# A change to a kernel

A Trainium2 kernel in raw Bass. Each change is traced through the code before it is run; then its result is given, and at the end why.

## The inputs

From the reference program:

~~~python
kernel_name = 'mk_xattn_seq_d2_seqx_r8_0c1eec'
~~~

The reference program's inputs, by name, type and shape:

~~~text
x: float32 [4, 256, 256]
ctx_2048: float32 [4, 1601, 256]
mask_Bx1xSxS2_ff0: float32 [4, 1, 256, 1601]
L0_xattn_Wq: float32 [256, 256]
L0_xattn_bq: float32 [256]
L0_xattn_Wk: float32 [256, 64]
L0_xattn_bk: float32 [64]
L0_xattn_Wv: float32 [256, 64]
L0_xattn_bv: float32 [64]
L0_xattn_Wo: float32 [256, 256]
L0_xattn_bo: float32 [256]
L0_xattn_gamma: float32 [256]
L0_xattn_beta: float32 [256]
L1_xattn_ln1_w: float32 [256]
L1_xattn_ln1_b: float32 [256]
L1_xattn_ln2_w: float32 [256]
L1_xattn_ln2_b: float32 [256]
L1_xattn_maa_x: float32 [256]
L1_xattn_maa_w: float32 [256]
L1_xattn_maa_k: float32 [256]
L1_xattn_maa_v: float32 [256]
L1_xattn_maa_r: float32 [256]
L1_xattn_maa_g: float32 [256]
L1_xattn_maa_w1: float32 [256, 160]
L1_xattn_maa_w2: float32 [5, 32, 256]
L1_xattn_time_decay: float32 [256]
L1_xattn_decay_w1: float32 [256, 64]
L1_xattn_decay_w2: float32 [64, 256]
L1_xattn_faaaa: float32 [32, 8, 1]
L1_xattn_Wr: float32 [256, 256]
L1_xattn_Wk: float32 [256, 256]
L1_xattn_Wv: float32 [256, 256]
L1_xattn_Wg: float32 [256, 256]
L1_xattn_Wo: float32 [256, 256]
L1_xattn_gn_w: float32 [256]
L1_xattn_gn_b: float32 [256]
L1_xattn_fmaa_k: float32 [256]
L1_xattn_fmaa_r: float32 [256]
L1_xattn_fWk: float32 [256, 256]
L1_xattn_fWr: float32 [256, 256]
L1_xattn_fWv: float32 [256, 256]
~~~

## The kernel

This version passes the check below. Parts that the changes do not touch are left out, as marked.

~~~python
from contextlib import ExitStack
import concourse.bass as bass
from concourse import mybir
ALU = mybir.AluOpType
ACT = mybir.ActivationFunctionType
AX = mybir.AxisListType
F32 = mybir.dt.float32
BF16 = mybir.dt.bfloat16
I32 = mybir.dt.int32
P = 128
B, L, C = 4, 256, 256
S = 1601
NH, KVH, HD = 32, 8, 8
GROUPS = NH // KVH
LT = L // P
CT = C // P
ST = -(-S // P)
SLAST = S - (ST - 1) * P
UNITS = KVH // 2
UH = 2 * GROUPS
SPLIT = 64
TERMS = 6
BANK = 512
SCALE = HD ** -0.5
NEG = -3.0e38
EPS0, EPS1 = 1e-6, 1e-5
Q_PART = (0, 0, 1, 1, 0, 2)
K_PART = (0, 1, 0, 1, 2, 0)
# ... lines 29 to 35 stand in the diff
E_PER_UNIT = E_PER_TILE * ST
E_PER_BATCH = E_PER_UNIT * UNITS
CTX_ROUNDS, KV_ROUNDS = -(-ST // 2), -(-ST // 4)
PREP = ([("ctxT", n, "act") for n in range(CTX_ROUNDS)] + [("xT", 0, "act"), ("q", 0, "dve")]
        + [("kv", n, "dve") for n in range(KV_ROUNDS)])
for _u in range(UNITS):
    PREP += [("qT", _u, "act"), ("kT", 2 * _u, "act"), ("kT", 2 * _u + 1, "dve")]
PREP_ACT = sum(r[2] == "act" for r in PREP)
PREP_DVE = len(PREP) - PREP_ACT
BEFORE_UNITS = len(PREP) - 3 * UNITS
def emptied(n):
    return sum(r[2] == "act" for r in PREP[:n]), sum(r[2] == "dve" for r in PREP[:n])
def count(batch, per_batch, n):
    reg, more = batch
    return more * per_batch + n if reg is None else reg * per_batch + (more * per_batch + n)
MIXES, DM, DD = 5, 32, 64
TURNED = ("Wk", "Wv", "Wr", "Wg", "Wo", "fWk", "fWr", "fWv")
VECTORS = ("ln1_w", "ln1_b", "ln2_w", "ln2_b", "maa_x", "maa_w", "maa_k", "maa_v", "maa_r", "maa_g",
           "time_decay", "faaaa", "gn_w", "gn_b", "fmaa_k", "fmaa_r")
LEAD, TURN = 4, 2
UNIT_LENGTH = 32
EXP_AT, VALUES_AT = (0.05, 0.1, 0.35, 0.55), 0.35
AHEAD = LEAD + 2
def order():
    tile = UNIT_LENGTH / ST
    items = []
    def add(at, *item):
        items.append((at, item))
    for g in range(UNITS + 2):
        for n in range(A_PER_UNIT):
            add(UNIT_LENGTH * g + n * UNIT_LENGTH / A_PER_UNIT, "max", g // UNITS, g % UNITS, n)
        if g <= UNITS:
            add(UNIT_LENGTH * (g + 1) + TURN - 0.9, "turn", g // UNITS, g % UNITS, 0)
    start, end = UNIT_LENGTH + AHEAD, UNIT_LENGTH * (UNITS + 1) + AHEAD
    for u in range(UNITS):
        after = UNIT_LENGTH * (u + 1) + LEAD
        for t in range(ST):
            for j in range(E_PER_TILE):
                add(after + tile * (t + EXP_AT[j]) + 0.1, "exp", 0, u, (t, j))
            if t:
                add(after + tile * (t + VALUES_AT), "values", 0, u, t - 1)
        add(after + UNIT_LENGTH + 0.05, "values", 0, u, ST - 1)
        add(after + UNIT_LENGTH + 0.06, "copy", 0, u, 0)
        add(after + UNIT_LENGTH + (2 * tile if u < UNITS - 1 else 1.5), "normal", 0, u, 0)
    def turned(at, batch, u):
        for k in range(3):
            add(at + 2 * k + 0.5, "prep", batch, 0, BEFORE_UNITS + 3 * u + k)
        add(at + 5.5, "v_copy", batch, u, 0)
    turned(start + 1, 0, UNITS - 1)
    at = start + 14
# ... lines 86 to 98 left out
    after = UNIT_LENGTH * UNITS
    for lt in range(LT):
# ... lines 101 to 131 left out
def build(nc, a, out):
    with ExitStack() as whole:
        def sb(name, shape, dt):
            return whole.enter_context(nc.sbuf_tensor(name, shape, dt))
        def sem(name):
            return whole.enter_context(nc.semaphore(name))
        held = {
# ... lines 139 to 151 left out
            "s0": sb("s0", [P, CT, B, HD], F32),
# ... lines 153 to 158 left out
def load_second_part(eng, held, loads_in, a):
# ... lines 160 to 173 left out
    for b in range(B):
        pairs.append((held["state_nat"][2 * b:2 * b + 2, :], a["ctx"][b, 0:2, :]))
        pairs.append((held["s0"][:, :, b, :],
# ... lines 177 to 183 left out
    for shape in ([HD, NH // 2, HD],
                  [HD, NH // 2, HD],
                  [NH // 2, HD],
                  [NH // 2, HD],
                  [1]):
        size = 1
        for n in shape:
            size *= n
        view = place[:, at:at + size]
        if len(shape) == 3:
            view = view.rearrange("p (t h s) -> p t h s", t=shape[0], h=shape[1])
        elif len(shape) == 2:
            view = view.rearrange("p (h s) -> p h s", h=shape[0])
        selectors.append(view)
        at += size
    return selectors
def attention(nc, sem, held, loads_in, a):
    x, ctx_in, mask, Wq, bq, Wk, bk, Wv, bv = (a[n] for n in ("x", "ctx", "mask", "Wq", "bq", "Wk0", "bk", "Wv0", "bv"))
    ident_f, o_nat = held["ident_f"], held["o_nat"]
    with ExitStack() as here:
        def sb(name, shape, dt):
            return here.enter_context(nc.sbuf_tensor(name, shape, dt))
        def psum(name, shape, dt):
            return here.enter_context(nc.psum_tensor(name, shape, dt))
        ident_b = sb("ident_b", [P, P], BF16)
        wq = sb("wq", [P, CT, C], F32)
        wkv = sb("wkv", [P, CT, 2 * KVH * HD], F32)
        bq_row = sb("bq_row", [P, C], F32)
        bkv_row = sb("bkv_row", [P, 2 * KVH * HD], F32)
        ones_col = sb("ones_col", [P, 1], F32)
        x_bat = sb("x_bat", [P, LT, C], F32)
        ctx_nat = held["ctx_nat"]
        ctx_t = sb("ctx_t", [P, CT, ST * P], F32)
        mask_max = sb("mask_max", [P, LT, S], F32)
        mask_exp = sb("mask_exp", [P, LT, S], F32)
        mask_abs = sb("mask_abs", [P, S], BF16)
        mask_sum = sb("mask_sum", [P, LT], F32)
        mask_any = sb("mask_any", [P, LT], F32)
        mask_flag = sb("mask_flag", [1, 1], I32)
        x_t = sb("x_t", [P, CT, L], F32)
        q_f = sb("q_f", [P, LT * C], F32)
        q_rest = sb("q_rest", [P, LT * C], F32)
        q_aug = sb("q_aug", [P, LT, NH, SPLIT], BF16)
        k_f = sb("k_f", [P, ST, KVH * HD], F32)
        k_rest = sb("k_rest", [P, ST * KVH * HD], F32)
        k_aug = sb("k_aug", [P, ST, KVH, SPLIT], BF16)
        v_f = sb("v_f", [P, ST, KVH * HD], F32)
        v_aug = sb("v_aug", [P, ST, KVH, 32], F32)
        q_t = sb("q_t", [P, UNITS, 2, GROUPS, L], BF16)
        k_t = sb("k_t", [P, UNITS, ST * P], BF16)
        max_part = sb("max_part", [P, LT, 2, GROUPS, CHUNKS_PER_ROW], F32)
        zeros = sb("zeros", [P, LT, 2, GROUPS], F32)
        neg_max = sb("neg_max", [P, LT, 2, GROUPS], F32)
        max_rest = sb("max_rest", [P, 2, LT, 2, GROUPS], F32)
        max_split = sb("max_split", [P, LT, 2, 3, GROUPS], BF16)
        max_t = sb("max_t", [24, L], BF16)
        probs = sb("probs", [P, 2, E_PER_TILE, BANK], F32)
# ... lines 241 to 247 stand in the diff
            return (ST * u + t) % 2
        def block_of(aug, term):
            return aug.rearrange("p t h c -> p (t h) c")[:, :, term * HD:(term + 1) * HD]
        def operand(what, i, src):
            src_b = src.bitcast(BF16)
            if what == "qT":
                return [(q_t[SPLIT * half:SPLIT * (half + 1), i, half].rearrange("p h l -> p (h l)"),
                         src_b[SPLIT * half:SPLIT * (half + 1), :]) for half in range(2)]
# ... lines 256 to 262 stand in the diff
        mask_exp_loaded = sem("mask_exp_loaded")
        v_copied = sem("v_copied")
        const_ready = sem("const_ready")
        bias_in = sem("bias_in")
        prep_full = sem("prep_full")
        prep_act = sem("prep_act")
        prep_dve = sem("prep_dve")
        operands_clear = sem("operands_clear")
        q_split = sem("q_split")
        k_split = sem("k_split")
        q_copied = sem("q_copied")
        k_copied = sem("k_copied")
        mask_summed = [sem(f"mask_summed{lt}") for lt in range(LT)]
        mask_counted = sem("mask_counted")
        mask_anyed = sem("mask_anyed")
        mask_flagged = sem("mask_flagged")
        max_full = sem("max_full")
        max_seen = sem("max_seen")
        flag_seen = sem("flag_seen")
        max_done = sem("max_done")
        max_ready = sem("max_ready")
        max_turned = sem("max_turned")
        max_copied = sem("max_copied")
        max_placed = sem("max_placed")
        sc_full = sem("sc_full")
        exp_done = sem("exp_done")
        pv_done = sem("pv_done")
        pv_copied = sem("pv_copied")
        o_turned = sem("o_turned")
        o_summed = sem("o_summed")
        bias_scaled = sem("bias_scaled")
        o_done = sem("o_done")
        o_free = sem("o_free")
        pool_step = sem("pool_step")
        selector_step = sem("selector_step")
        POOL_START, MAX_STEPS = 5, 5
        POOL_PER_BATCH = UNITS * MAX_STEPS
        with nc.Block() as block:
            @block.sync
            def _(sp):
                sp.dma_start(wkv[:, :, 0:KVH * HD], Wk.rearrange("(t p) n -> p t n", p=P)).then_inc(weights_in, 16)
                sp.dma_start(wkv[:, :, KVH * HD:], Wv.rearrange("(t p) n -> p t n", p=P)).then_inc(weights_in, 16)
                sp.dma_start(wq[:], Wq.rearrange("(t p) n -> p t n", p=P)).then_inc(weights_in, 16)
                sp.sem_inc(max_placed, 16)
                def load_context(b):
                    sp.dma_start(x_bat[:], x[b, :, :].rearrange("(t p) c -> p t c", p=P)).then_inc(ctx_loaded, 16)
                    sp.dma_start(ctx_nat[:, 0:ST - 1, :],
                                 ctx_in[b, 0:(ST - 1) * P, :].rearrange("(t p) c -> p t c", p=P)).then_inc(ctx_loaded, 16)
                    sp.dma_start(ctx_nat[0:SLAST, ST - 1, :], ctx_in[b, (ST - 1) * P:S, :]).then_inc(ctx_loaded, 16)
                def load_mask(b, lt):
                    sp.dma_start(mask_max[:, lt, :], mask[b, 0, lt * P:(lt + 1) * P, :]).then_inc(mask_loaded[lt], 16)
                def load_mask_exp(b):
                    sp.dma_start(mask_exp[:], mask[b, 0, :, :].rearrange("(t p) s -> p t s", p=P)).then_inc(mask_exp_loaded, 16)
                def place_maxima(batch, u):
                    sp.wait_ge(max_copied, count(batch, UNITS, u + 1))
                    for half in range(2):
                        row = SPLIT * half + TERMS * HD
                        sp.dma_start(q_t[row:row + 3, u, half, :, :], max_t[12 * half:12 * half + 12, :]).then_inc(max_placed, 16)
# ... lines 321 to 326 left out
                with sp.Fori(0, B - 1) as b:
                    sp.wait_ge(prep_act, b * PREP_ACT + (CTX_ROUNDS + 1))
                    load_context(b + 1)
                    for u in range(1, UNITS):
                        if u == UNITS - 1:
                            sp.wait_ge(max_done, b * A_PER_BATCH + (A_PER_BATCH - A_PER_UNIT // 2 + MAX_BUFFERS - 1))
# ... lines 333 to 335 left out
                    sp.wait_ge(max_done, b * A_PER_BATCH + (A_PER_BATCH + MAX_BUFFERS - 1))
# ... lines 337 to 340 left out
                    sp.wait_ge(sc_full, b * E_PER_BATCH + E_PER_BATCH)
# ... lines 342 to 415 left out
            def _(pe):
                pe.sem_inc(pv_done, 2)
                pe.sem_inc(o_turned, 1)
                pe.sem_inc(max_turned, 1)
                pe.wait_ge(const_ready, 1)
                pe.wait_ge(weights_in, 48)
                def prep(batch, n, ahead):
# ... lines 423 to 427 left out
                        else:
                            out = ring[n % 4]
# ... lines 430 to 437 left out
                                pe.wait_ge(ctx_loaded, count(batch, 48, 48))
                            for t in range(2 * i, min(2 * i + 2, ST)):
                                r = rows_of(t)
                                for j in range(CT):
                                    at = (2 * (t % 2) + j) * P
                                    mm = pe.transpose(out[:, at:at + r], ctx_nat[0:r, t, j * P:(j + 1) * P], ident_f[0:r, 0:r])
                        elif what == "xT":
                            for lt in range(LT):
                                for j in range(CT):
                                    mm = pe.transpose(out[:, j * L + lt * P:j * L + (lt + 1) * P],
                                                      x_bat[:, lt, j * P:(j + 1) * P], ident_f[:])
                        elif what == "q":
                            pe.wait_ge(prep_act, count(batch, PREP_ACT, CTX_ROUNDS + 1))
                            for lt in range(LT):
                                for j in range(CT):
                                    mm = pe.matmul(out[:, lt * C:(lt + 1) * C], x_t[:, j, lt * P:(lt + 1) * P], wq[:, j, :],
                                                   start=(j == 0), stop=(j == CT - 1))
                        elif what == "kv":
                            for t in range(4 * i, min(4 * i + 4, ST)):
                                r = rows_of(t)
                                for j in range(CT):
                                    mm = pe.matmul(out[0:r, (t % 4) * P:(t % 4 + 1) * P], ctx_t[:, j, t * P:t * P + r],
                                                   wkv[:, j, :], start=(j == 0), stop=(j == CT - 1))
                        elif what == "qT":
                            if i == 0:
                                pe.wait_ge(q_split, count(batch, 5, 5))
                                pe.wait_ge(q_copied, count(batch, 1, 1))
                            for hh in range(GROUPS):
                                for lt in range(LT):
                                    pair = q_aug[:, lt, UH * i + 2 * hh:UH * i + 2 * hh + 2, :].rearrange("p h c -> p (h c)")
                                    at = hh * L + lt * P
                                    mm = pe.transpose(out_b[:, at:at + P], pair, ident_b[:])
                        else:
                            if i == 0:
                                pe.wait_ge(k_split, count(batch, 5, 5))
                                pe.wait_ge(k_copied, count(batch, 1, 1))
                            for t in range(8 * (i % 2), min(8 * (i % 2) + 8, ST)):
                                r = rows_of(t) + rows_of(t) % 2
                                at = (t % 8) * P
                                mm = pe.transpose(out_b[:, at:at + r],
                                                  k_aug[0:r, t, i - i % 2:i - i % 2 + 2, :].rearrange("p h c -> p (h c)"), ident_b[0:r, 0:r])
                        mm.then_inc(prep_full, 1)
                def row_max(batch, u, n, first):
                    row, k = divmod(n, CHUNKS_PER_ROW)
                    lt, half, hh = row // UH, row // GROUPS % 2, row % GROUPS
                    a = A_PER_UNIT * u + n
                    if n == 0:
                        by_act, by_dve = emptied(BEFORE_UNITS + 3 * (u + 1))
                        pe.wait_ge(prep_act, count(batch, PREP_ACT, by_act))
                        pe.wait_ge(prep_dve, count(batch, PREP_DVE, by_dve))
# ... lines 488 to 497 stand in the diff
                    pe.wait_ge(pool_step, count(batch, POOL_PER_BATCH, POOL_START + MAX_STEPS * (u + 1)))
                    side_bank_free()
                    side_user[0] = ("turn", batch, u)
                    for lt in range(LT):
                        mm = pe.transpose(p_side[0:24, :].bitcast(BF16)[:, lt * P:(lt + 1) * P],
                                          max_split[:, lt].rearrange("p a k h -> p (a k h)"), ident_b[:])
                    mm.then_inc(max_turned, 1)
                def scores(batch, u, t, j, masked):
                    e = E_PER_UNIT * u + E_PER_TILE * t + j
                    half, r = j // 2, rows_of(t)
                    heads = slice(2 * (j % 2), 2 * (j % 2) + 2)
                    if t == 0 and j == 0:
# ... lines 510 to 517 stand in the diff
                            for lt in range(LT):
                                at = h * L + lt * P
                                mm = pe.matmul(out[:, at:at + P], mask_exp[:, lt, t * P:t * P + r], ident_f[:],
                                               start=False, stop=(lt == LT - 1 and h == 1))
# ... lines 522 to 528 stand in the diff
                    for j in range(4):
                        mm = pe.matmul(p_pv[32 * j:32 * j + 32, :], v_aug[0:r, t, 2 * u + j // 2, :], probs[0:r, t_buf(u, t), j, :],
                                       start=(t == 0), stop=(t == ST - 1), tile_position=(0, 32 * j))
                    mm.then_inc(pv_done, 1)
                def turn_output(batch, u):
                    pe.wait_ge(pv_copied, count(batch, UNITS, u + 2))
                    side_bank_free()
                    side_user[0] = ("normal", batch, u)
                    for lt in range(LT):
                        for e in range(2):
                            k = 2 * lt + e
                            mm = pe.transpose(p_side[:, k * P:(k + 1) * P], pv_sb[:, e * L + lt * P:e * L + (lt + 1) * P], ident_f[:])
                    mm.then_inc(o_turned, 1)
                def count_mask(batch):
                    pe.wait_ge(mask_anyed, count(batch, 1, 1))
                    side_bank_free()
                    side_user[0] = ("mask_count", batch, 0)
                    for lt in range(LT):
                        mm = pe.matmul(p_side[0:1, 0:1], mask_any[:, lt:lt + 1], ones_col[:], start=(lt == 0), stop=(lt == LT - 1))
                    mm.then_inc(mask_counted, 1)
                side_user = [None]
                def side_bank_free():
                    if side_user[0] is None:
                        return
                    kind, batch, n = side_user[0]
                    if kind == "prep":
                        if PREP[n][2] == "act":
                            pe.wait_ge(prep_act, count(batch, PREP_ACT, emptied(n + 1)[0]))
                        else:
                            pe.wait_ge(prep_dve, count(batch, PREP_DVE, emptied(n + 1)[1]))
                    elif kind == "mask_count":
                        pe.wait_ge(mask_flagged, count(batch, 1, 1))
                    elif kind == "turn":
                        pe.wait_ge(max_copied, count(batch, UNITS, n + 1))
                    elif kind == "normal":
                        pe.wait_ge(o_done, count(batch, UNITS, n + 2))
                    else:
                        pe.wait_ge(max_copied, count(batch, UNITS, 1))
                        pe.wait_ge(o_done, count(batch, UNITS, 1))
                def walk(items, reg, masked, more=0, first=False):
                    side_user[0] = None if first else ("step", (reg, more), 0)
                    for kind, batch, u, n in items:
                        batch = (reg, more + batch)
                        if kind == "max":
                            row_max(batch, u, n, first)
                        elif kind == "exp":
                            scores(batch, u, *n, masked)
                        elif kind == "values":
                            values(batch, u, n)
                        elif kind == "turn":
                            turn_maxima(batch, u)
                        elif kind == "normal":
                            turn_output(batch, u)
                        elif kind == "prep":
                            prep(batch, n, not first or n >= BEFORE_UNITS + 3)
                        elif kind == "mask_count":
                            count_mask(batch)
                def by_mask(items, reg, more=0):
                    pe.wait_ge(mask_flagged, count((reg, more), 1, 1))
                    pe.sem_inc(flag_seen, 1)
                    flag = pe.value_load(mask_flag[0:1, 0:1])
                    with pe.If(flag > 0):
                        walk(items, reg, True, more)
                    with pe.Else():
                        walk(items, reg, False, more)
                walk(FIRST_STEP, None, False, first=True)
                with pe.Fori(0, B - 1) as b:
                    by_mask(STEP, b)
                by_mask(LAST_STEP, None, B - 1)
            @block.scalar
            def _(act):
# ... lines 600 to 606 stand in the diff
                    for term, part in enumerate(parts):
                        first = parts.index(part)
                        if term != first:
                            act.wait_ge(split, count(batch, 5, 2 * part + 1))
                            last = act.activation(block_of(aug, term), block_of(aug, first), ACT.Copy)
                    last.then_inc(copied, 1)
                def prep(batch, n, ahead):
                    what, i, who = PREP[n]
                    if who != "act":
                        return
                    act.wait_ge(prep_full, count(batch, len(PREP), n + 1))
                    src = p_side[:] if ahead else ring[n % 4]
                    if what == "ctxT":
                        tiles = min(2, ST - 2 * i)
                        w = rows_of(2 * i)
                        ins = act.activation(
                            ctx_t[:, :, 2 * i * P:(2 * i + tiles) * P].rearrange("p j (t s) -> p t j s", s=P)[:, :, :, 0:w],
                            src[:, 0:tiles * CT * P].rearrange("p (t j s) -> p t j s", j=CT, s=P)[:, :, :, 0:w], ACT.Copy)
                    elif what == "xT":
                        ins = act.activation(x_t[:].rearrange("p j l -> p (j l)"), src, ACT.Copy)
                    else:
                        for to, of in operand(what, i, src):
                            ins = act.activation(to, of, ACT.Copy)
                    ins.then_inc(prep_act, 1)
                def exponential(batch, u, t, j):
                    r, e = rows_of(t), E_PER_UNIT * u + E_PER_TILE * t + j
# ... lines 633 to 639 stand in the diff
                        if kind == "exp":
                            exponential(batch, u, *n)
                        elif kind == "turn":
                            act.wait_ge(max_turned, count(batch, UNITS, u + 2))
                            act.wait_ge(max_placed, count(batch, 32 * UNITS, 32 * u + 16))
                            act.activation(max_t[:], p_side[0:24, :].bitcast(BF16)[:, 0:L], ACT.Copy).then_inc(max_copied, 1)
                        elif kind == "copy":
                            act.wait_ge(pv_done, count(batch, UNITS * ST, ST * (u + 1) + 2))
                            act.wait_ge(o_turned, count(batch, UNITS, u + 1))
                            act.activation(pv_sb[:], p_pv[:], ACT.Copy).then_inc(pv_copied, 1)
                        elif kind == "prep":
                            prep(batch, n, not first or n >= BEFORE_UNITS + 3)
                        elif kind == "copy_terms":
                            copy_terms(batch, u)
                        elif kind == "mask_sum":
                            act.wait_ge(mask_loaded[u], count(batch, 16, 16))
                            if not (first and u == 0):
                                act.wait_ge(mask_summed[1 - u], count(batch, 1, u))
                            act.activation(mask_abs[:], mask_max[:, u, :], ACT.Abs, accum_out=mask_sum[:, u:u + 1])\
                                .then_inc(mask_summed[u], 1)
                walk(FIRST_STEP, None, first=True)
                with act.Fori(0, B - 1) as b:
                    walk(STEP, b)
                walk(LAST_STEP, None, B - 1)
            @block.vector
            def _(dve):
                dve.sem_inc(max_done, MAX_BUFFERS - 1)
                dve.sem_inc(o_done, 1)
                dve.memset(q_aug[:], 0.0).then_inc(operands_clear, 1)
                dve.memset(k_aug[:], 0.0).then_inc(operands_clear, 1)
                dve.memset(k_f[:], 0.0).then_inc(operands_clear, 1)
                dve.memset(q_t[:], 0.0).then_inc(operands_clear, 1)
                dve.wait_ge(operands_clear, 4)
                dve.memset(k_aug[:, :, :, TERMS * HD:TERMS * HD + 3], 1.0).then_inc(operands_clear, 1)
                dve.wait_ge(const_ready, 1)
                dve.wait_ge(operands_clear, 5)
                dve.wait_ge(bias_in, 48)
                dve.tensor_scalar(bq_row[:], bq_row[:], SCALE, None, ALU.mult).then_inc(bias_scaled, 1)
                dve.wait_ge(bias_scaled, 1)
                def split(batch, which, step):
                    full, rest, aug, parts, done = (
                        (q_f[:], q_rest, q_aug[:], Q_PART, q_split),
                        (k_f[:].rearrange("p t n -> p (t n)"), k_rest, k_aug[:], K_PART, k_split))[which]
                    def left(k):
                        value = full if k == 0 else rest[:]
                        return value.rearrange("p (h d) -> p h d", d=HD)
                    k = step // 2
                    part = block_of(aug, parts.index(k))
                    if step:
                        dve.wait_ge(done, count(batch, 5, step))
                    else:
                        dve.wait_ge(prep_dve, count(batch, PREP_DVE, 1 + KV_ROUNDS if which else 1))
                    if step % 2 == 0:
                        dve.tensor_copy(part, left(k)).then_inc(done, 1)
                    else:
                        dve.tensor_tensor(left(k + 1), left(k), part, ALU.subtract).then_inc(done, 1)
                def prep(batch, n, ahead):
                    what, i, who = PREP[n]
                    if who != "dve":
                        return
                    dve.wait_ge(prep_full, count(batch, len(PREP), n + 1))
                    src = p_side[:] if ahead else ring[n % 4]
                    if what == "q":
                        for lt in range(LT):
                            for half in range(2):
                                def cols(ap, order):
                                    return ap.rearrange(order, u=UNITS, half=2, h=GROUPS)
                                ins = dve.scalar_tensor_tensor(
                                    out=cols(q_f[:, lt * C:(lt + 1) * C], "p (u h half d) -> p u h half d")[:, :, :, half, :],
                                    in0=cols(src[:, lt * C:(lt + 1) * C], "p (u half h d) -> p u half h d")[:, :, half, :, :],
                                    scalar=SCALE, in1=cols(bq_row[:], "p (u half h d) -> p u half h d")[:, :, half, :, :],
                                    op0=ALU.mult, op1=ALU.add)
                    elif what == "kT":
                        for to, of in operand(what, i, src):
                            ins = dve.tensor_copy(to, of)
                    else:
                        if i == 0 and ahead:
                            dve.wait_ge(v_copied, count(batch, UNITS, 0))
                        tiles, r, w = min(4, ST - 4 * i), rows_of(4 * i), KVH * HD
                        both = src[0:r, 0:tiles * P].rearrange("p (t n) -> p t n", n=P)
                        bias = bkv_row[0:r, :].unsqueeze(1).to_broadcast([r, tiles, P])
                        dve.tensor_tensor(k_f[0:r, 4 * i:4 * i + tiles, :], both[:, :, 0:w], bias[:, :, 0:w], ALU.add)
                        ins = dve.tensor_tensor(v_f[0:r, 4 * i:4 * i + tiles, :], both[:, :, w:], bias[:, :, w:], ALU.add)
                    ins.then_inc(prep_dve, 1)
                def row_max(batch, u, n, first):
                    row, k = divmod(n, CHUNKS_PER_ROW)
                    lt, half, hh = row // UH, row // GROUPS % 2, row % GROUPS
                    lo, hi = CHUNK_EDGES[k], CHUNK_EDGES[k + 1]
                    if u == 0 and n in (0, A_PER_UNIT // 2):
                        dve.wait_ge(mask_loaded[lt], count(batch, 16, 16))
                    if n == 0 and not (first and u == 0):
# ... lines 731 to 737 stand in the diff
                        dve.wait_ge(max_done, count(batch, A_PER_BATCH, A_PER_UNIT * (u + 1) + MAX_BUFFERS - 1))
                        dve.wait_ge(pool_step, count(batch, POOL_PER_BATCH, POOL_START + MAX_STEPS * u))
                        dve.tensor_reduce(neg_max[:], max_part[:], AX.X, ALU.max, negate=True).then_inc(max_ready, 1)
                def normal(batch, u):
                    dve.wait_ge(o_turned, count(batch, UNITS, u + 2))
                    turned = p_side[:].rearrange("p (t e j c) -> p t e j c", t=LT, e=2, j=4)
                    dve.reciprocal(row_sum[:].rearrange("p t e j -> p (t e) j"),
                                   p_side[:].rearrange("p (k j c) -> p k j c", k=4, j=4)[:, :, :, HD]).then_inc(o_summed, 1)
                    dve.wait_ge(o_summed, count(batch, UNITS, u + 1))
                    reg, more = batch
                    for lt in range(LT):
                        ins = dve.tensor_tensor(
                            o_nat[:, more if reg is None else reg, lt, UH * HD * u:UH * HD * (u + 1)].rearrange("p (j e d) -> p e j d", e=2, d=HD),
                            turned[:, lt, :, :, 0:HD],
                            row_sum[:, lt].unsqueeze(3).to_broadcast([P, 2, 4, HD]), ALU.mult)
                    ins.then_inc(o_done, 1)
                def walk(items, reg, more=0, first=False):
                    for kind, batch, u, n in items:
                        batch = (reg, more + batch)
                        if kind == "max":
                            row_max(batch, u, n, first)
                        elif kind == "normal":
                            normal(batch, u)
                        elif kind == "prep":
                            prep(batch, n, not first or n >= BEFORE_UNITS + 3)
                        elif kind == "split":
                            split(batch, u, n)
                        elif kind == "mask_any":
                            for lt in range(LT):
                                dve.wait_ge(mask_summed[lt], count(batch, 1, 1))
                            dve.tensor_scalar(mask_any[:], mask_sum[:], 0.0, None, ALU.is_gt).then_inc(mask_anyed, 1)
                        elif kind == "mask_flag":
                            dve.wait_ge(mask_counted, count(batch, 1, 1))
                            dve.tensor_scalar(mask_flag[:], p_side[0:1, 0:1], 0.5, None, ALU.is_gt).then_inc(mask_flagged, 1)
                walk(FIRST_STEP, None, first=True)
                with dve.Fori(0, B - 1) as b:
                    walk(STEP, b)
                walk(LAST_STEP, None, B - 1)
PAIRS = B // 2
CHUNKS = CT * B
ROUNDS_OF = {"turn_w": (1, "act"), "turn_vec": (1, "act"), "turn_o": (2, "act"), "out0": (2, "dve"), "turn_x": (2, "dve"),
             "mix": (2, "act"), "dec1": (1, "act"), "dec2": (2, "act"), "own": (2, "dve"), "spread": (4, "dve"), "sum": (1, "dve"),
             "mean": (2, "dve"), "var": (1, "act"), "inverse": (2, "dve"), "out1": (2, "dve"), "turn_c": (2, "dve"), "fk": (2, "act"), "fr": (2, "act"),
             "fv": (2, "dve")}
ROUNDS_OF.update({f"m{f}": (2, "dve") for f in range(MIXES)})
ROUNDS_OF.update({f"p{f}": (2, "act") for f in range(1, MIXES)})
def merged(one, other):
    at = [((k + 0.5) / len(stages), stage) for stages in (one, other) for k, stage in enumerate(stages)]
    return [stage for _, stage in sorted(at, key=lambda x: x[0])]
def stage_order():
# ... lines 788 to 812 left out
def mixing(nc, sem, held, loads_in, out):
    with ExitStack() as here:
        def sb(name, shape, dt=F32):
            return here.enter_context(nc.sbuf_tensor(name, shape, dt))
# ... lines 817 to 839 left out
        bank = [here.enter_context(nc.psum_tensor(f"bank{n}", [P, BANK], F32)) for n in range(8)]
# ... lines 841 to 881 left out
        def half(ps):
# ... lines 883 to 885 left out
        def bank_of(name, n):
            return bank[ROUNDS.index((name, n)) % 8]
# ... lines 888 to 893 left out
        with nc.Block() as block:
            @block.gpsimd
            def _(pool):
# ... lines 897 to 918 left out
                def first_state(n):
# ... lines 920 to 922 left out
                    pool.tensor_scalar(states[n % 2][:, :, 0], held["s0"][:, j, b, :], 1.0, None, ALU.mult).then_inc(s0_placed, 1)
# ... lines 924 to 935 left out
            def _(pe):
                at = [0]
                def next_bank(name, n):
# ... lines 939 to 944 left out
                    return bank[here % 8]
# ... lines 946 to 958 left out
                def channels_out(name, n, source, weight):
                    nb, jo = place(n)
                    out = next_bank(name, n)
                    for j in range(CT):
                        mm = pe.matmul(half(out), weight[:, j, jo * P:(jo + 1) * P], two(source[:, j], nb),
# ... lines 964 to 989 left out
                def mix(g):
                    pe.wait_ge(xxx_ready, CT * (g + 1))
                    for n in rounds("mix", g):
                        nb, last = n // 2, n % 2
                        out = next_bank("mix", n)
                        lo, hi = ((MIXES - 1) * DM, MIXES * DM) if last else (0, (MIXES - 1) * DM)
                        for j in range(CT):
                            mm = pe.matmul(half(out[0:hi - lo, :]), held["maa_w1"][:, j, lo:hi], two(xxx[:, j], nb), start=(j == 0), stop=(j == CT - 1))
                        mm.then_inc(full["mix"], 1)
                def mixed_by(f, g):
                    for n in rounds(f"m{f}", g):
# ... lines 1001 to 1008 left out
                        pe.matmul(out[:], w[:, j * P:(j + 1) * P], t[:, nb * BANK:(nb + 1) * BANK], start=True, stop=True)\
# ... lines 1010 to 1015 left out
                def dec1(g):
                    pe.wait_ge(mixed_ready[0], 2 * g + 2)
                    out = next_bank("dec1", g)
                    for j in range(CT):
                        mm = pe.matmul(half(out[0:DD, :]), held["decay_w1"][:, j, :], two(mixed[0][:, j], g), start=(j == 0), stop=(j == CT - 1))
                    mm.then_inc(full["dec1"], 1)
                def dec2(g):
                    pe.wait_ge(done["dec1"], g + 1)
                    for n in rounds("dec2", g):
                        nb, j = place(n)
                        out = next_bank("dec2", n)
                        pe.matmul(out[:], held["decay_w2"][:, j * P:(j + 1) * P], dec[0:DD, nb * BANK:(nb + 1) * BANK], start=True, stop=True)\
                            .then_inc(full["dec2"], 1)
                def own(g):
                    for n in rounds("own", g):
# ... lines 1031 to 1033 left out
                        pe.matmul(half(out), heads[:].rearrange("p h s -> p (h s)"), two(mixed[2][:, j], nb), start=True, stop=True)\
# ... lines 1035 to 1050 left out
                def head_mean(g):
                    pe.wait_ge(done["sum"], CHUNKS // PAIRS * (g + 1))
                    for n in rounds("mean", g):
                        nb, j = place(n)
                        out = next_bank("mean", n)
                        pe.matmul(half(out), eighth.rearrange("p h s -> p (h s)"), two(xxx[:, j], nb), start=True, stop=True)\
# ... lines 1057 to 1066 left out
                def inverse(g):
                    for n in rounds("inverse", g):
                        nb, j = place(n)
                        pe.wait_ge(widened, n + 1)
                        out = half(next_bank("inverse", n))
# ... lines 1072 to 1105 left out
            def _(act):
# ... lines 1107 to 1113 left out
                def turn_vec(_):
# ... lines 1115 to 1119 left out
                    lo, hi = CT * VECTORS.index("gn_w"), CT * VECTORS.index("gn_b") + CT
                    act.activation(cols[:, lo:hi], cols[:, lo:hi], ACT.Copy, scale=0.5).then_inc(gn_halved, 1)
# ... lines 1122 to 1124 left out
                def mix(g):
                    act.wait_ge(full["turn_w"], len(TURNED))
                    for n, ps in each("mix", g):
                        nb, last = n // 2, n % 2
                        to = (lo_last[0:DM] if last else lo_rank)[:, nb * BANK:(nb + 1) * BANK]
                        act.activation(to, ps[0:DM, :] if last else ps[:], ACT.Tanh).then_inc(done["mix"], 1)
                def dec1(g):
                    for n, ps in each("dec1", g):
                        act.activation(dec[0:DD, n * BANK:(n + 1) * BANK], ps[0:DD, :], ACT.Tanh).then_inc(done["dec1"], 1)
                def dec2(g):
                    for n, ps in each("dec2", g):
                        nb, j = place(n)
                        act.activation(two(w_all[:, j], nb), half(ps), ACT.Exp, bias=col("time_decay", j)).then_inc(done["dec2"], 1)
                    for n in rounds("dec2", g):
# ... lines 1139 to 1141 left out
                        act.activation(w, w, ACT.Exp, scale=-1.0).then_inc(w_ready, 1)
                def projected(f, g):
                    to = {1: k_all, 2: v_all, 3: r_all, 4: g_all}[f]
                    for n, ps in each(f"p{f}", g):
                        nb, j = place(n)
                        ins = act.activation(two(to[:, j], nb), half(ps), ACT.Copy)
                        if f == 4:
                            ins = act.activation(two(xxx[:, j], nb), half(ps), ACT.Tanh, scale=0.5)
# ... lines 1150 to 1173 left out
                def fk(g):
                    for n, ps in each("fk", g):
                        nb, j = place(n)
                        act.activation(two(k_all[:, j], nb), half(ps), ACT.Relu).then_inc(done["fk"], 1)
# ... lines 1178 to 1189 left out
            def _(dve):
# ... lines 1191 to 1259 left out
                def mix(f, g):
# ... lines 1261 to 1263 left out
                    for n, ps in each(f"m{f}", g):
                        nb, j = place(n)
                        dve.scalar_tensor_tensor(out=two(mixed[f % 3][:, j], nb), in0=half(ps), scalar=col("maa_" + "wkvrg"[f], j),
                                                 in1=two(sx[:, j], nb), op0=ALU.add, op1=ALU.mult).then_inc(done[f"m{f}"], 1)
                def own(g):
# ... lines 1269 to 1275 left out
                    for n, ps in each("own", g):
                        nb, j = place(n)
                        dve.tensor_tensor(two(sx[:, j], nb), half(ps), two(v_all[:, j], nb), ALU.mult).then_inc(done["own"], 1)
# ... lines 1279 to 1283 left out
                def recur(n):
# ... lines 1285 to 1291 left out
                    for i, ps in each("spread", n):
                        t = 2 * (i - 4 * n)
                        dve.tensor_tensor(kv_in[:, t:t + 2, :], half(ps),
# ... lines 1295 to 1305 left out
                def mean(g):
                    dve.wait_ge(done["sum"], CHUNKS // PAIRS * (g + 1))
                    for n, ps in each("mean", g):
                        nb, j = place(n)
                        dve.tensor_tensor(two(k_all[:, j], nb), two(xxx[:, j], nb), half(ps), ALU.subtract).then_inc(done["mean"], 1)
# ... lines 1311 to 1314 left out
                def inverse(g):
                    dve.wait_ge(gn_halved, 1)
                    for n, ps in each("inverse", g):
                        nb, j = place(n)
                        d = two(k_all[:, j], nb)
                        dve.tensor_tensor(d, d, half(ps), ALU.mult).then_inc(done["inverse"], 1)
# ... lines 1321 to 1368 left out
~~~

## The check

Each version is built for the chip and then run in the instruction-level simulator with its race detector on. The run must end, and the outputs must be finite and agree with the reference within bounds. A version can fail by a data race, a semaphore race, a deadlock, NaN or inf, wrong values, a read of memory that it has not written, or a refusal by the build. The simulator fills memory that was never written with NaN and refuses most reads of bytes that still belong to an earlier tile. The race detector takes semaphore waits and drains, with what follows from them, as order. Queue order serves between TensorE's matmuls and transposes, except in the row-tile case below; on another engine it does not order a compute instruction's write after an earlier compute instruction's read, whatever the distance. It also counts as data races, when nothing orders them, two engines on one PSUM bank and 32-partition quadrant, reads included; two matmuls from different row tiles of one tiling mode into one bank and quadrant; and two Pool instructions in which different Q7 cores both read or both write the same 16 partitions, the cores being counted from each operand's start partition. A wait on an engine's compute instruction covers its earlier compute instructions. Most reads of SBUF or PSUM bytes last written under another tensor's name are refused, padding included.

## Change 1, to the kernel above

~~~diff
--- before.py
+++ after.py
@@ -29,7 +29,7 @@
 CHUNK_EDGES = (0, 401, 801, 1201, S)
 CHUNKS_PER_ROW = len(CHUNK_EDGES) - 1
 CHUNK_BANKS = -(-max(hi - lo for lo, hi in zip(CHUNK_EDGES, CHUNK_EDGES[1:])) // BANK)
-MAX_BUFFERS = 4 // CHUNK_BANKS
+MAX_BUFFERS, SCORE_BUFFERS = 3, 3
 A_PER_UNIT = UH * LT * CHUNKS_PER_ROW
 A_PER_BATCH = A_PER_UNIT * UNITS
 E_PER_TILE = 4
@@ -241,7 +241,7 @@
         pv_sb = sb("pv_sb", [P, BANK], F32)
         row_sum = sb("row_sum", [P, LT, 2, 4], F32)
         p_max = psum("p_max", [P, MAX_BUFFERS, CHUNK_BANKS, BANK], F32)
-        p_sc = psum("p_sc", [P, 2, BANK], F32)
+        p_sc = psum("p_sc", [P, SCORE_BUFFERS, BANK], F32)
         p_pv = psum("p_pv", [P, BANK], F32)
         p_side = psum("p_side", [P, BANK], F32)
         def t_buf(u, t):
@@ -256,7 +256,7 @@
             lo = 8 * (i % 2) * P
             hi = min(lo + 8 * P, S)
             return [(k_t[:, i // 2, lo:hi], src_b[:, 0:hi - lo])]
-        ring = [p_max[:, k // CHUNK_BANKS, k % CHUNK_BANKS, :] for k in range(4)]
+        ring = [*(p_max[:, k, 0, :] for k in range(MAX_BUFFERS)), *(p_sc[:, k, :] for k in range(4 - MAX_BUFFERS))]
         weights_in = sem("weights_in")
         ctx_loaded = sem("ctx_loaded")
         mask_loaded = [sem(f"mask_loaded{lt}") for lt in range(LT)]
@@ -488,10 +488,10 @@
                     if first and u == 0 and n < MAX_BUFFERS:
                         pe.wait_ge(prep_act, emptied(BEFORE_UNITS + 3)[0])
                     else:
-                        pe.wait_ge(max_done, count(batch, A_PER_BATCH, a))
+                        pe.wait_ge(max_done, count(batch, A_PER_BATCH, max(a, MAX_BUFFERS - 1)))
                     for bank, s0 in enumerate(range(CHUNK_EDGES[k], CHUNK_EDGES[k + 1], BANK)):
                         s1 = min(s0 + BANK, CHUNK_EDGES[k + 1])
-                        mm = pe.matmul(p_max[:, n % MAX_BUFFERS, bank, 0:s1 - s0], q_t[:, u, half, hh, lt * P:(lt + 1) * P],
+                        mm = pe.matmul(p_max[:, (A_PER_UNIT * u + n) % MAX_BUFFERS, bank, 0:s1 - s0], q_t[:, u, half, hh, lt * P:(lt + 1) * P],
                                        k_t[:, u, s0:s1], start=True, stop=True)
                     mm.then_inc(max_full, 1)
                 def turn_maxima(batch, u):
@@ -510,8 +510,8 @@
                         pe.wait_ge(max_placed, count(batch, 32 * UNITS, 32 * (u + 1) + 16))
                         if masked and u == 0:
                             pe.wait_ge(mask_exp_loaded, count(batch, 16, 16))
-                    pe.wait_ge(exp_done, count(batch, E_PER_BATCH, e + 1))
-                    out = p_sc[0:r, e % 2, :]
+                    pe.wait_ge(exp_done, count(batch, E_PER_BATCH, max(e + 1, SCORE_BUFFERS)))
+                    out = p_sc[0:r, e % SCORE_BUFFERS, :]
                     mm = pe.matmul(out, k_t[:, u, t * P:t * P + r], q_t[:, u, half, heads, :], start=True, stop=not masked)
                     if masked:
                         for h in range(2):
@@ -522,7 +522,7 @@
                     mm.then_inc(sc_full, 1)
                 def values(batch, u, t):
                     r = rows_of(t)
-                    pe.wait_ge(exp_done, count(batch, E_PER_BATCH, E_PER_UNIT * u + E_PER_TILE * (t + 1) + 2))
+                    pe.wait_ge(exp_done, count(batch, E_PER_BATCH, E_PER_UNIT * u + E_PER_TILE * (t + 1) + SCORE_BUFFERS))
                     if t == 0:
                         pe.wait_ge(v_copied, count(batch, UNITS, u + 1))
                         pe.wait_ge(pv_copied, count(batch, UNITS, u + 1))
@@ -600,7 +600,7 @@
                 act.dma_start(bq_row[:], bq.partition_broadcast(P)).then_inc(bias_in, 16)
                 act.dma_start(bkv_row[:, 0:KVH * HD], bk.partition_broadcast(P)).then_inc(bias_in, 16)
                 act.dma_start(bkv_row[:, KVH * HD:], bv.partition_broadcast(P)).then_inc(bias_in, 16)
-                act.sem_inc(exp_done, 2)
+                act.sem_inc(exp_done, SCORE_BUFFERS)
                 act.sem_inc(pv_copied, 1)
                 def copy_terms(batch, which):
                     aug, parts, split, copied = ((q_aug[:], Q_PART, q_split, q_copied), (k_aug[:], K_PART, k_split, k_copied))[which]
@@ -633,7 +633,7 @@
                     act.wait_ge(sc_full, count(batch, E_PER_BATCH, e + 1))
                     if j == 0:
                         act.wait_ge(pv_done, count(batch, UNITS * ST, ST * u + t + 1))
-                    act.activation(probs[0:r, t_buf(u, t), j, :], p_sc[0:r, e % 2, :], ACT.Exp).then_inc(exp_done, 1)
+                    act.activation(probs[0:r, t_buf(u, t), j, :], p_sc[0:r, e % SCORE_BUFFERS, :], ACT.Exp).then_inc(exp_done, 1)
                 def walk(items, reg, more=0, first=False):
                     for kind, batch, u, n in items:
                         batch = (reg, more + batch)
@@ -731,7 +731,7 @@
                         dve.wait_ge(max_ready, count(batch, UNITS, u))
                     dve.wait_ge(max_full, count(batch, A_PER_BATCH, A_PER_UNIT * u + n + 1))
                     dve.sem_inc(max_seen, 1)
-                    sc = p_max[:, n % MAX_BUFFERS].rearrange("p a n -> p (a n)")[:, 0:hi - lo]
+                    sc = p_max[:, (A_PER_UNIT * u + n) % MAX_BUFFERS].rearrange("p a n -> p (a n)")[:, 0:hi - lo]
                     dve.tensor_tensor_reduce(sc, sc, mask_max[:, lt, lo:hi], 1.0, NEG, ALU.add, ALU.max,
                                              max_part[:, lt, half, hh, k:k + 1]).then_inc(max_done, 1)
                     if n == A_PER_UNIT - 1:
~~~

### Trace

1. The diff, in order.
- Constants: `MAX_BUFFERS` becomes 3 and `SCORE_BUFFERS = 3` is new.
- `p_sc`: from 2 banks to `SCORE_BUFFERS`. `p_max` follows `MAX_BUFFERS`.
- `ring`: three `p_max` banks, then `p_sc[:, 0, :]`.
- PE `row_max`: the `max_done` wait takes `max(a, MAX_BUFFERS - 1)`, and the slot index becomes `(A_PER_UNIT * u + n) % MAX_BUFFERS`.
- PE `scores`: the wait becomes `max(e + 1, SCORE_BUFFERS)`, the slot `e % SCORE_BUFFERS`.
- PE `values`: the constant 2 becomes `SCORE_BUFFERS`.
- ACT: the `exp_done` seed becomes 3, and the exponential's slot is `e % SCORE_BUFFERS`.
- DVE `row_max`: the same new slot index as PE.

2. Sizes. The chunk edges 0, 401, 801, 1201, 1601 give widths 401, 400, 400, 400, so `CHUNK_BANKS` is 1 and the old `MAX_BUFFERS` was 4. PSUM before: 4 + 2 + 1 + 1 = 8 banks. After: 3 + 3 + 1 + 1 = 8 banks of 2 KiB, or 16 KiB per partition, exactly what the Trainium skill's PSUM page gives. Each slot is one full bank, so no two slots share one. `A_PER_UNIT` = 8 * 2 * 4 = 64, `A_PER_BATCH` = 256, `E_PER_UNIT` = 4 * 13 = 52, `E_PER_BATCH` = 208.

3. Ring. Does `ring[n % 4]` still name four different banks? Entries 0 to 2 are `p_max` slots 0, 1, 2, and `range(4 - 3)` adds `p_sc` slot 0. Each is a [128, 512] F32 view, as before. The writer on PE and the readers on ACT and DVE index the same list, so each read uses the name the bytes were written under. PE's reuse waits lie in the left-out lines; a rotation of four distinct banks is kept.

4. Handover from ring to its second users. The non-ahead preps are n = 0 to 15: `BEFORE_UNITS` = 7 + 1 + 1 + 4 = 13, plus 3. `ring[3]` is last used by n = 15, a DVE `kT`. Could `scores` e = 0 write `p_sc` slot 0 while DVE still reads it? `exp_done` is already 3 from the seed, so that wait orders nothing. PE's first `row_max`, however, at n == 0 and u == 0, executes `pe.wait_ge(prep_act, ...)` and `pe.wait_ge(prep_dve, ...)` for `emptied(16)`, covering every reader of all four ring banks. The first score also waits on `max_placed` for unit 0, reached only after unit 0's maxima are reduced, turned and copied, so it comes later. The same two waits cover `p_max` slots 0 to 2 for n = 0, 1, 2, whose own wait is `prep_act` only.

5. Max slots inside a batch. DVE seeds `max_done` with `MAX_BUFFERS - 1` = 2, so its value is 2 + completed reductions. Batch 0: a = 3 waits for 3, one completed, step 0; slot 0 was step 0's. a = 4 waits for 4, steps 0 and 1 complete; slot 1 was step 1's. At a unit edge, a = 63 has slot 0, a = 64 has slot 1 and waits for 64, so 62 complete, through step 61; 61 % 3 = 1 is the previous user. The old `n % MAX_BUFFERS` would restart at a unit edge, since 64 % 3 = 1; the new index does not. DVE computes the same index from the same u and n.

6. Batch edge. 256 % 3 = 1, so a = 255 has slot 0 and the next a = 0 has slot 0 again. Is the wait strong enough? For batch b, a = 0 waits for 256b + max(0, 2) = 256b + 2: all 256b reductions complete, including step 255. a = 1 has slot 1, last used by 253, and waits for the same value. a = 2 has slot 2, last used by 254, likewise. a = 3 waits for 256b + 3, so the new step 0 is complete. The final batch gives 768 + the same numbers. The suspected overwrite is closed by the `max`.

7. Could that stricter wait hang? At a = 0 PE has already issued max 255's matmul, and DVE's step 255 waits only for `max_full`. Both engines walk the same step lists; each visible DVE wait for PE, in `prep`, `normal` and `mask_flag`, concerns an item that PE meets in its own walk. The post-255 `pool_step` wait follows the increment of `max_done`. The construction of the lists is partly left out; no cycle follows from the printed lines. In the steady state PE waits for one reduction more than with four buffers, again one whose matmul has been issued.

8. Other `max_done` waits. DVE's own, `A_PER_UNIT * (u + 1) + MAX_BUFFERS - 1`, is 66 for u = 0: 64 complete. SP's waits carry `MAX_BUFFERS - 1` too: 256b + 226 means 224 complete, the first half of the last unit; 256b + 258 means all 256. Both track the new seed.

9. Score slots. `exp_done` is 3 + completed exponentials. e = 0, 1, 2 wait for 3 and get slots 0, 1, 2. e = 3 waits for 4: exponential 0 complete, slot 0 free. Middle: e = 52, slot 1, waits for 53: 50 complete, through 49, and 49 % 3 = 1. Batch edge: 207 % 3 = 0, and the next e = 0 also has slot 0; it waits for 208b + 3, so all 208b are complete. e = 1 (slot 1, last 205) and e = 2 (slot 2, last 206) wait for the same. ACT reads `e % SCORE_BUFFERS` after `sc_full` reaches e + 1. PE may run one score further ahead than before. Exponential 207 precedes the next batch's e = 0 in work, and its score is already issued, so its completion does not need e = 0.

10. `values`. It waits for 52u + 4(t + 1) + 3, so exactly 4(t + 1) exponentials of the unit are complete. For t = 12, u = 3: 211, all 208. The probability buffer is still guarded by ACT's `pv_done` wait at j == 0, seed 2; the deeper score queue does not touch `probs`. A seed of 3 with a leftover 2 would have let an unfinished exponential through, but this line moved with it.

11. Accumulation flags. Each score has `start=True` over its whole [r, 512] output, and the masked additions follow in the same bank on PE. The Trainium skill's PSUM page states that such a start clears the bits over that bank and the written quadrants, so prep leftovers in `p_sc` slot 0 do not enter. The last tile has r = 65, and ACT reads only those rows. Left-out lines might contain another wait on `exp_done`; nothing printed shows one.

12. Weighing. No fault is found on the printed lines. The riskiest new access is the first write of `p_max` slot 0 and `p_sc` slot 0 in each later batch, where the slot repeats back to back; the `max(a, MAX_BUFFERS - 1)` and `max(e + 1, SCORE_BUFFERS)` waits close it. The ring's share in `p_sc` is closed by the n == 0 waits. A pass is expected, with the left-out lines as the remaining doubt.

Verdict before the run: it passes the check (chance of passing: 91 in 100).

### Result

The version passed the check.

## Why change 1 passed

A near version failed with a data race:

~~~text
PsumBankConflict: PSUM bank conflict (core 0): DVE READ(p_max) and the earlier PE WRITE(p_max) both use PSUM bank 0, partitions 0-31, and nothing orders them: the earlier instruction is PE instruction #190 and engine DVE is only synchronized with PE instructions through #189.
Prior Instruction I-720 :  PE Matmult wait:S[max_done]>=64 out=[dt.float32@p_max_set:[[1536, 128], [1, 401]]] in=[dt.bfloat16@k_t_set+1664:[[6656, 128], [1, 401]], dt.bfloat16@q_t_set+2048:[[8192, 128], [1, 128]]] start_tensor_calc=True stop_tensor_calc=True tile_size=(128, 128) tile_position=(0, 0)  update:S[max_full]++1
[cut]
~~~

From that version to this one:

~~~diff
--- before.py
+++ after.py
@@ -492,5 +492,5 @@
                     for bank, s0 in enumerate(range(CHUNK_EDGES[k], CHUNK_EDGES[k + 1], BANK)):
                         s1 = min(s0 + BANK, CHUNK_EDGES[k + 1])
-                        mm = pe.matmul(p_max[:, n % MAX_BUFFERS, bank, 0:s1 - s0], q_t[:, u, half, hh, lt * P:(lt + 1) * P],
+                        mm = pe.matmul(p_max[:, (A_PER_UNIT * u + n) % MAX_BUFFERS, bank, 0:s1 - s0], q_t[:, u, half, hh, lt * P:(lt + 1) * P],
                                        k_t[:, u, s0:s1], start=True, stop=True)
                     mm.then_inc(max_full, 1)
@@ -732,5 +732,5 @@
                     dve.wait_ge(max_full, count(batch, A_PER_BATCH, A_PER_UNIT * u + n + 1))
                     dve.sem_inc(max_seen, 1)
-                    sc = p_max[:, n % MAX_BUFFERS].rearrange("p a n -> p (a n)")[:, 0:hi - lo]
+                    sc = p_max[:, (A_PER_UNIT * u + n) % MAX_BUFFERS].rearrange("p a n -> p (a n)")[:, 0:hi - lo]
                     dve.tensor_tensor_reduce(sc, sc, mask_max[:, lt, lo:hi], 1.0, NEG, ALU.add, ALU.max,
                                              max_part[:, lt, half, hh, k:k + 1]).then_inc(max_done, 1)
~~~

The easiest place to break is the unit edge. `A_PER_UNIT` is 64 and 64 % 3 = 1, so with three buffers a slot index taken from `n` alone restarts out of turn. With four buffers 64 % 4 = 0, and `n % MAX_BUFFERS` was safe.

This version uses `(A_PER_UNIT * u + n) % MAX_BUFFERS` on PE and DVE. Step 64 takes slot 1, last used by step 61. Its wait `max_done` >= 64, less the seed of 2, means 62 reductions are complete, through step 61.

The near version differs only in those two index lines. There, n = 63 and the next n = 0 both take slot 0, while the same wait leaves reductions 62 and 63 open. The message fits: the PE matmul has `wait:S[max_done]>=64`, writes 401 columns at the start of `p_max`, and its offsets `k_t_set+1664` (13 * 128) and `q_t_set+2048` (2 * 4 * 256) are unit 1. DVE is synchronized only through #189, and the matmul is #190. The DVE read is likely step 63's; the message does not name its step.

The deciding rule, from the check's text and the PSUM page: two engines on one bank and quadrant need an order between them.

At the batch edge slot 0 does repeat (255, then 0). There `max(a, MAX_BUFFERS - 1)` makes a = 0 wait for 256b + 2, all 256b reductions. No run of a version with three buffers and without that `max` is shown.

The trace in hindsight. Step 5 decided it: it ran a = 63 and a = 64, found slots 0 and 1, and matched 62 completed reductions to step 61. It said that the old index would restart at the unit edge, but did not follow that to the bank conflict which the near run shows. Step 6 closed the batch edge, and steps 9 and 10 closed the score slots and the `values` wait.

Steps 3, 7 and 11 leaned on left-out lines: PE's ring reuse waits, the item lists, and any other wait on `exp_done`. The pass settles those doubts for the simulator only; nothing about the chip follows from it.

To carry over. When a buffer count changes from one that divides the steps per unit or batch to one that does not, compute slot and wait for the last step of one unit and the first steps of the next, on both engines. Where the index restarts per batch, check that the wait there covers every earlier user.
